# A change to a kernel

A Trainium2 kernel in raw Bass. Each change is traced through the code before it is run; then its result is given, and at the end why.

## The inputs

From the reference program:

~~~python
kernel_name = 'mk_perceiver_d1_seqx_r2_b5b8dc'
~~~

The reference program's inputs, by name, type and shape:

~~~text
x: float32 [2, 128, 2048]
ctx_4096: float32 [2, 2048, 2048]
L0_xattn_x1_scale: float32 [1]
L0_xattn_x1_zp: float32 [1]
L0_xattn_x2_scale: float32 [1]
L0_xattn_x2_zp: float32 [1]
L0_attn_Wq: float32 [2048, 2048]
L0_attn_Wkv: float32 [2048, 128]
L0_attn_Wo: float32 [2048, 2048]
L0_ffn_qweight: int32 [256, 2048]
L0_ffn_qzeros: int32 [16, 256]
L0_ffn_scales: float32 [16, 2048]
L0_ffn_bias: float32 [2048]
~~~

## The kernel

This version passes the check below. Parts that the changes do not touch are left out, as marked.

~~~python
import numpy as np
import concourse.bass as bass
from concourse import mybir
from contextlib import ExitStack
F32 = mybir.dt.float32
F32R = mybir.dt.float32r
BF16 = mybir.dt.bfloat16
U8 = mybir.dt.uint8
U16 = mybir.dt.uint16
I32 = mybir.dt.int32
ALU = mybir.AluOpType
ACT = mybir.ActivationFunctionType
AXX = mybir.AxisListType.X
P = 128
B = 2
D = 2048
KT = D // P
CH = 512
NCH = D // CH
HEADS = 32
DH = D // HEADS
GRP = 4
PAIRS = KT // GRP
UNITS = B * GRP
EPS = 1e-5
QSHIFT = 128.0
MASKED = -3.0e38
RING = 4
Q8 = 8
BITS = 4
GROUPSIZE = 128
QROWS = D * BITS // 32
HALVES = QROWS // P
PACK = 32 // BITS
PER_GROUP = GROUPSIZE // PACK
CTX_TILES = B * KT
GROUPS = D // GROUPSIZE
NPAIR = KT // 2
CBLK = 32
W_Q, W_O, W_F, W_END = 0, 16, 32, 48
USED = list(range(W_O + 3)) + [W_O + 4, W_O + 3] + list(range(W_O + 5, W_END))
def slot_of(w):
    return w % RING if w < W_O else (w - W_O) % (RING + 1)
def before_in_slot(w):
    if w < W_O + RING:
        return w - RING
    return W_O - 1 if w == W_O + RING else w - RING - 1
def slopes():
    start = 2.0 ** (-2.0 ** (-(np.log2(HEADS) - 3)))
    return [float(np.float32(start ** (i + 1))) for i in range(HEADS)]
def perceiver(nc, x, ctx_in, s1, z1, s2, z2, wq, wkv, wo, qweight, qzeros, scales, bias, out):
    ctx_tiles = ctx_in.rearrange("b (t p) n -> (b t) p n", p=P)
    wq_rows = wq.rearrange("(p t) n -> p t n", t=KT)
    wkv_rows = wkv.rearrange("(p t) n -> p t n", t=KT)
    wo_rows = wo.rearrange("(t p) n -> p t n", p=P)
    with ExitStack() as ec:
        def sb(name, shape, dt):
            return ec.enter_context(nc.sbuf_tensor(name, shape, dt))
        def sem(name):
            return ec.enter_context(nc.semaphore(name))
        resid = sb("resid", [P, B, D], F32)
        work = sb("work", [P, B, D], F32)
        with nc.sbuf_tensor("nib_pad", [P, D], F32), nc.sbuf_tensor("nib_a", [P, D], F32) as nib_a:
            pass
        xt_hi = sb("xt_hi", [P, KT, B * P], F32R)
        with nc.sbuf_tensor("raw_fifth", [P, D], F32) as raw_fifth, nc.sbuf_tensor("corr_r", [P, D], F32R) as corr_r:
            pass
        xt_lo = sb("xt_lo", [P, KT, B * P], F32R)
        w_hi = sb("w_hi", [P, RING, D], F32R)
        with nc.sbuf_tensor("raw", [P, RING, D], F32) as raw:
            pass
        w_lo = sb("w_lo", [P, RING, D], F32R)
        with nc.sbuf_tensor("scale", [P, HALVES, D], F32) as scale:
            pass
        alibi = sb("alibi", [P, GRP, 2 * PAIRS, P], F32)
        with nc.sbuf_tensor("a16", [P, B, D], BF16) as a16, nc.sbuf_tensor("a8", [P, B, D], U8) as a8:
            pass
        with nc.sbuf_tensor("kv_pad", [P, D], F32), nc.sbuf_tensor("kv_raw", [P, D], F32) as kv_raw:
            pass
        hd_hi = sb("hd_hi", [P, KT, B * P], F32R)
        with nc.sbuf_tensor("at", [P, KT, B * P], BF16) as at, nc.sbuf_tensor("q16", [P, 2, D], BF16) as q16:
            pass
        hd_lo = sb("hd_lo", [P, KT, B * P], F32R)
        with nc.sbuf_tensor("q8", [P, Q8, D], U8) as q8:
            pass
        with nc.sbuf_tensor("packed", [P, HALVES, D], I32) as packed:
            pass
        qt_hi = sb("qt_hi", [P, B, PAIRS, P], F32R)
        qt_lo = sb("qt_lo", [P, B, PAIRS, P], F32R)
        prob_t = sb("prob_t", [P, 2, 2 * CH], F32)
        with nc.sbuf_tensor("sel", [P, NCH, P], F32) as sel:
            pass
        with nc.sbuf_tensor("scale_hi", [P, HALVES, D], BF16) as scale_hi:
            pass
        k_split = sb("k_split", [P, 2, B, 2, P], F32R)
        sb("scale_end", [P, D // 2], F32)
        kv_t = sb("kv_t", [P, B * P], F32)
        k_t = sb("k_t", [P, B * P], F32)
        v_rows = sb("v_rows", [P, B, DH], F32)
        ident = sb("ident", [P, P], F32)
        ident16 = sb("ident16", [P, P], BF16)
        ones16 = sb("ones16", [P, P], BF16)
        group_of = sb("group_of", [P, HALVES, P], F32R)
        rsum = sb("rsum", [P, B * P], F32R)
        prm_row = sb("prm_row", [1, 4], F32)
        one_cols = sb("one_cols", [1, P], F32)
        prm = sb("prm", [P, 4], F32)
        inv = sb("inv", [P, 4], F32)
        dif = sb("dif", [P, 4], F32)
        ss = sb("ss", [P, 1], F32)
        kdd = sb("kdd", [P, 1], F32)
        rowsum = sb("rowsum", [P, B], F32)
        rowterm = sb("rowterm", [P, B], F32)
        warm = sb("warm", [P, 1], F32)
        eps_col = sb("eps_col", [P, 1], F32)
        stats = sb("stats", [P, B, NCH, 6], F32)
        mv = sb("mv", [P, B, 2], F32)
        var4 = sb("var4", [P, B], F32)
        sd2 = sb("sd2", [P, B], F32)
        nt = sb("nt", [P, 2], F32)
        rstd = sb("rstd", [P, B], F32)
        neg_mx = sb("neg_mx", [P, 2, 8], F32)
        den = sb("den", [P, 2, 8], F32)
        rden = sb("rden", [P, 2, 8], F32)
        part_lo = sb("part_lo", [P, 2], F32)
        one_row = sb("one_row", [P, 1], F32)
        q_rows_at = [work[:, 0, 0:CH], work[:, 0, CH:2 * CH]]
        colsum_at = work[:, 0, 2 * CH:3 * CH]
        prob_slots = [work[:, 1, 0:D // 2], work[:, 1, D // 2:D], work[:, 0, D // 2:D]]
        corr = work[:, 0]
        corr_z = work[:, 1]
        nib_slots = [nib_a[:], work[:, 0], work[:, 1]]
        zraw = kv_t[:].bitcast(I32)
        rsum_t = k_t[:]
        rtmp = kv_t[:]
        kv_hi_t = hd_hi[:].rearrange("p k m -> p (k m)")[:, 0:D]
        kv_lo_t = hd_hi[:].rearrange("p k m -> p (k m)")[:, D:2 * D]
        alibi_flat = alibi[:].rearrange("p g h k -> p g (h k)")
        hi_slots = [w_hi[:, s] for s in range(RING)] + [xt_hi[:].rearrange("p k m -> p (k m)")[:, 0:D]]
        lo_slots = [w_lo[:, s] for s in range(RING)] + [xt_lo[:].rearrange("p k m -> p (k m)")[:, 0:D]]
        raw_slots = [raw[:, s] for s in range(RING)] + [raw_fifth[:]]
        bank = ec.enter_context(nc.psum_tensor("bank", [P, 8, CH], F32))
        x_loaded = [sem(f"x_loaded{b}") for b in range(B)]
        prm_loaded = sem("prm_loaded")
        prm_spread = sem("prm_spread")
        wkv_loaded = sem("wkv_loaded")
        ctx_loaded = [sem(f"ctx_loaded{s}") for s in range(RING)]
        w_loaded = [sem(f"w_loaded{s}") for s in range(RING + 1)]
        packed_loaded = sem("packed_loaded")
        scales_loaded = sem("scales_loaded")
        corr_loaded = sem("corr_loaded")
        bias_loaded = sem("bias_loaded")
        k_dup = sem("k_dup")
        k_zero = sem("k_zero")
        k_hi_set = sem("k_hi_set")
        k_lo_set = sem("k_lo_set")
        stored = sem("stored")
        idents_set = sem("idents_set")
        eps_set = sem("eps_set")
        pool_step = sem("pool_step")
        alibi_set = sem("alibi_set")
        dve_step = sem("dve_step")
        prm_set = sem("prm_set")
        var_set = sem("var_set")
        sd_set = sem("sd_set")
        a16_set = sem("a16_set")
        norm1 = sem("norm1")
        a8_set = sem("a8_set")
        at_done = sem("at_done")
        at_set = sem("at_set")
        ctx_q = sem("ctx_q")
        ctx_c = sem("ctx_c")
        ctx_mm = sem("ctx_mm")
        sel_zero = sem("sel_zero")
        sel_set = sem("sel_set")
        colsum_out = sem("colsum_out")
        ctx_done = sem("ctx_done")
        resid1 = sem("resid1")
        norm_set = sem("norm_set")
        tr_done = sem("tr_done")
        hi_out = sem("hi_out")
        lo_out = sem("lo_out")
        w_hi_set = sem("w_hi_set")
        w_lo_set = sem("w_lo_set")
        f_hi_set = sem("f_hi_set")
        f_lo_set = sem("f_lo_set")
        kv_hi_set = sem("kv_hi_set")
        kv_lo_set = sem("kv_lo_set")
        w_used = sem("w_used")
        q_done = sem("q_done")
        kv_done = sem("kv_done")
        kv_out = sem("kv_out")
        vt_done = sem("vt_done")
        v_out = sem("v_out")
        q_out = sem("q_out")
        qt_done = sem("qt_done")
        qt_hi_out = sem("qt_hi_out")
        qt_lo_out = sem("qt_lo_out")
        score_done = sem("score_done")
        score_out = sem("score_out")
        mx_set = sem("mx_set")
        exp_done = sem("exp_done")
        prob_set = sem("prob_set")
        pt_done = sem("pt_done")
        pt_out_act = sem("pt_out_act")
        pt_out_dve = sem("pt_out_dve")
        av_done = sem("av_done")
        masks_set = sem("masks_set")
        corr_zero = sem("corr_zero")
        corr_set = sem("corr_set")
        corr_hi = sem("corr_hi")
        corr_split = sem("corr_split")
        nib_set = sem("nib_set")
        scale_set = sem("scale_set")
        d8_set = sem("d8_set")
        rs_done = sem("rs_done")
        rs_set = sem("rs_set")
        rs_out = sem("rs_out")
        o_done = sem("o_done")
        resid2 = sem("resid2")
        ffn_done = sem("ffn_done")
        final_set = sem("final_set")
        block = ec.enter_context(nc.Block())
        COLSUM_BANK = (4, 3)
        AT_BANK = 6
        Q_BANK = (0, 4)
        QT_BANK, SCORE_BANK, PROB_BANK, HEADS_BANK = 1, 2, 5, 7
        O_BANK = ((0, 4), (1, 2), (0, 4), (6, 7))
        def tr_bank(n, g):
            if n == 0:
                return g % 3
            return 1 + g % 3 if n == 1 else 4 * (n % B) + g
        def nibble_values(m, e):
            return nib_slots[m % 3].bitcast(BF16).rearrange("p (n e) -> p n e", e=2)[:, :, e]
        def arrivals(w):
            return 16 * sum(slot_of(v) == slot_of(w) for v in range(w + 1))
        def slot_free(engine, w):
            if w >= RING:
                engine.wait_ge(w_used, USED.index(before_in_slot(w)) + 1)
        def attention_over(engine):
            engine.wait_ge(lo_out, 4 * B + UNITS)
        @block.sync
        def _(sp):
            for i, p in enumerate((s1, z1, s2, z2)):
                sp.dma_start(prm_row[0:1, i:i + 1], p.unsqueeze(0)).then_inc(prm_loaded, 16)
            sp.dma_start(resid[:, 0, :], x[0]).then_inc(x_loaded[0], 16)
            for s in range(RING):
                sp.dma_start(raw[:, s, :], ctx_tiles[s]).then_inc(ctx_loaded[s], 16)
            sp.dma_start(resid[:, 1, :], x[1]).then_inc(x_loaded[1], 16)
            for i in range(RING, CTX_TILES):
                if i == KT + 6:
                    sp.wait_ge(a16_set, 2)
                    sp.dma_start(kv_raw[:].rearrange("p (t n) -> p t n", t=KT), wkv_rows).then_inc(wkv_loaded, 16)
                sp.wait_ge(ctx_q, i - RING + 1)
                sp.dma_start(raw[:, i % RING, :], ctx_tiles[i]).then_inc(ctx_loaded[i % RING], 16)
            def load_granule(rows, base, w):
                slot_free(sp, w)
                n, kq = divmod(w - base, 4)
                sp.dma_start(raw_slots[slot_of(w)].rearrange("p (t n) -> p t n", t=4),
                             rows[:, 4 * kq:4 * kq + 4, n * CH:(n + 1) * CH]).then_inc(w_loaded[slot_of(w)], 16)
            for w in range(W_Q, W_O):
                if w < RING:
                    sp.wait_ge(ctx_q, CTX_TILES - RING + w + 1)
                load_granule(wq_rows, W_Q, w)
            for w in range(W_O, W_O + 8):
                load_granule(wo_rows, W_O, w)
            attention_over(sp)
            sp.wait_ge(corr_zero, 1)
            for blk in range(3):
                r = slice(CBLK * blk, CBLK * blk + GROUPS)
                sp.dma_start(zraw[r, :], qzeros).then_inc(corr_loaded, 16)
                sp.dma_start(corr[r, :], scales).then_inc(corr_loaded, 16)
            for w in range(W_O + 8, W_F):
                load_granule(wo_rows, W_O, w)
                if w - W_O in (8, 9):
                    h = w - W_O - 8
                    for i in range(GROUPS // HALVES):
                        g = h * (GROUPS // HALVES) + i
                        sp.dma_start(scale[i * PER_GROUP:(i + 1) * PER_GROUP, h, :],
                                     scales[g:g + 1, :].to_broadcast([PER_GROUP, D])).then_inc(scales_loaded, 16)
                if w - W_O in (10, 11):
                    h = w - W_O - 10
                    sp.dma_start(packed[:, h, :], qweight[h * P:(h + 1) * P, :]).then_inc(packed_loaded, 16)
                if w - W_O == 11:
                    sp.wait_ge(corr_set, 1)
                    for blk in range(2):
                        sp.dma_start(corr[CBLK * blk + GROUPS:CBLK * blk + GROUPS + 1, :],
                                     bias.unsqueeze(0)).then_inc(bias_loaded, 16)
            for b in range(B):
                for n in range(NCH):
                    c = slice(n * CH, (n + 1) * CH)
                    sp.wait_ge(final_set, NCH * b + n + 1)
                    sp.dma_start(out[b, :, c], resid[:, b, c]).then_inc(stored, 16)
            sp.wait_ge(stored, 16 * B * NCH)
        @block.gpsimd
        def _(pool):
            steps = [0]
            def link(ins):
                steps[0] += 1
                ins.then_inc(pool_step, 1)
                pool.wait_ge(pool_step, steps[0])
            nc.gpsimd.memset(one_cols[:], 1.0).then_inc(idents_set, 1)
            nc.gpsimd.memset(eps_col[:], EPS / 4).then_inc(eps_set, 1)
            link(nc.gpsimd.memset(ident16[:], 0.0))
            nc.gpsimd.affine_select(out=ident16[:], in_=ident16[:], compare_op=ALU.not_equal, fill=1.0, base=0,
                                    pattern=[[-1, P]], channel_multiplier=1).then_inc(idents_set, 1)
            nc.gpsimd.memset(ones16[:], 1.0).then_inc(idents_set, 1)
            link(nc.gpsimd.memset(ident[:], 0.0))
            nc.gpsimd.affine_select(out=ident[:], in_=ident[:], compare_op=ALU.not_equal, fill=1.0, base=0,
                                    pattern=[[-1, P]], channel_multiplier=1).then_inc(idents_set, 1)
            kq = kv_t[:, 0:P]
            link(nc.gpsimd.iota(kv_t[:, P:2 * P].bitcast(I32), pattern=[[1, P]], base=0, channel_multiplier=-1))
            link(nc.gpsimd.tensor_copy(kq, kv_t[:, P:2 * P].bitcast(I32)))
            link(nc.gpsimd.affine_select(out=kq, in_=kq, compare_op=ALU.is_ge, fill=MASKED, base=0,
                                         pattern=[[-1, P]], channel_multiplier=1))
            sl = slopes()
            for h in range(HEADS):
                g, r = divmod(h, 2 * PAIRS)
                last = nc.gpsimd.tensor_scalar(alibi[:, g, r, :], kq, sl[h], None, ALU.mult)
            last.then_inc(alibi_set, 1)
            pool.wait_ge(alibi_set, 1)
            wide = kv_t[:].rearrange("p (h c) -> p h c", h=HALVES)
            link(nc.gpsimd.memset(wide, 0.0))
            for h in range(HALVES):
                for blk in range(3):
                    c0 = CBLK * blk + h * (GROUPS // HALVES)
                    own = wide[:, h, c0:c0 + GROUPS // HALVES]
                    link(nc.gpsimd.memset(own, 1.0))
                    link(nc.gpsimd.affine_select(out=own, in_=own, compare_op=ALU.is_ge, fill=0.0, base=0,
                                                 pattern=[[-PER_GROUP, GROUPS // HALVES]], channel_multiplier=1))
                    link(nc.gpsimd.affine_select(out=own, in_=own, compare_op=ALU.is_ge, fill=0.0,
                                                 base=PER_GROUP - 1, pattern=[[PER_GROUP, GROUPS // HALVES]],
                                                 channel_multiplier=-1))
            nc.gpsimd.tensor_copy(group_of[:], wide).then_inc(masks_set, 1)
            link(nc.gpsimd.memset(part_lo[:], 0.0))
            link(nc.gpsimd.memset(part_lo[CBLK:2 * CBLK, 0:1], -1.0))
            link(nc.gpsimd.memset(part_lo[2 * CBLK:3 * CBLK, 1:2], -1.0))
            link(nc.gpsimd.memset(one_row[:], 0.0))
            for blk in range(2):
                pool.wait_ge(masks_set, 1 + blk)
                nc.gpsimd.affine_select(out=one_row[:], in_=one_row[:], compare_op=ALU.not_equal, fill=1.0,
                                        base=-(CBLK * blk + GROUPS), pattern=[[0, 1]],
                                        channel_multiplier=1).then_inc(masks_set, 1)
            pool.wait_ge(ctx_done, B * NCH)
            nc.gpsimd.memset(k_split[:].bitcast(F32), 0.0).then_inc(k_zero, 1)
            attention_over(pool)
            link(nc.gpsimd.memset(zraw.bitcast(F32), 0.0))
            nc.gpsimd.memset(corr, 0.0).then_inc(corr_zero, 1)
        @block.scalar
        def _(act):
            def sqrt_of(n):
                b = n % B
                act.wait_ge(var_set, n + 1)
                nc.scalar.activation(sd2[:, b:b + 1], mv[:, b, 1:2], ACT.Sqrt, bias=eps_col[:],
                                     scale=0.25).then_inc(sd_set, 1)
            def round_ctx(i):
                act.wait_ge(ctx_loaded[i % RING], 16 * (i // RING + 1))
                if i >= Q8:
                    act.wait_ge(ctx_c, i - Q8 + 1)
                nc.scalar.activation(q8[:, i % Q8], raw[:, i % RING, :], ACT.Identity, bias=prm[:, 3:4],
                                     scale=inv[:, 2:3]).then_inc(ctx_q, 1)
            def quantise_rows(b):
                act.wait_ge(norm1, b + 1)
                nc.scalar.activation(a8[:, b], work[:, b, :], ACT.Identity, bias=prm[:, 1:2],
                                     scale=inv[:, 0:1]).then_inc(a8_set, 1)
            def upper(n, g):
                b = n % B
                to = xt_hi if n < B else hd_hi
                act.wait_ge(tr_done, 4 * n + g + 1)
                nc.scalar.activation(to[:, 4 * g:4 * g + 4, b * P:(b + 1) * P],
                                     bank[:, tr_bank(n, g), :].rearrange("p (t m) -> p t m", t=4),
                                     ACT.Copy).then_inc(hi_out, 1)
            def upper_w(w):
                s = slot_of(w)
                act.wait_ge(w_loaded[s], arrivals(w))
                nc.scalar.activation(hi_slots[s], raw_slots[s], ACT.Copy).then_inc(w_hi_set, 1)
            def q_rows(u):
                n, b = divmod(u, B)
                if b == 0:
                    act.wait_ge(q_done, n + 1)
                else:
                    act.wait_ge(w_used, USED.index(W_Q + 4 * n + 3) + 1)
                if u >= 2:
                    act.wait_ge(qt_done, u - 1)
                nc.scalar.activation(q_rows_at[u % 2], bank[:, Q_BANK[u % B], :], ACT.Copy).then_inc(q_out, 1)
            def q_t_hi(u):
                act.wait_ge(qt_done, u + 1)
                if u >= 2:
                    act.wait_ge(score_done, u - 1)
                nc.scalar.activation(qt_hi[:, u % B], bank[:, QT_BANK, :].rearrange("p (t m) -> p t m", t=4),
                                     ACT.Copy).then_inc(qt_hi_out, 1)
            def exps(u):
                act.wait_ge(mx_set, u + 1)
                prob = prob_slots[u % 3]
                for h in range(2 * PAIRS):
                    c = slice(h * P, (h + 1) * P)
                    ins = nc.scalar.activation(prob[:, c], prob[:, c], ACT.Exp, scale=-1.0,
                                               bias=neg_mx[:, u % 2, h:h + 1], accum_out=den[:, u % 2, h:h + 1])
                ins.then_inc(exp_done, 1)
            def probs_t_out(u):
                act.wait_ge(pt_done, 2 * u + 1)
                if u >= 2:
                    act.wait_ge(av_done, u - 1)
                nc.scalar.activation(prob_t[:, u % 2, 0:CH], bank[:, PROB_BANK, :], ACT.Copy).then_inc(pt_out_act, 1)
            def heads_hi(u):
                g, b = divmod(u, B)
                act.wait_ge(av_done, u + 1)
                nc.scalar.activation(hd_hi[:, 4 * g:4 * g + 4, b * P:(b + 1) * P],
                                     bank[:, HEADS_BANK, :].rearrange("p (t m) -> p t m", t=4),
                                     ACT.Copy).then_inc(hi_out, 1)
# ... lines 411 to 482 left out
            def less_eight(m):
                act.wait_ge(nib_set, m + 1)
                values = nib_slots[m % 3]
                nc.scalar.activation(values.bitcast(BF16), values.bitcast(U16), ACT.Copy,
                                     bias=-8.0).then_inc(d8_set, 1)
            for w in range(W_O + 6, W_O + 14):
                upper_w(w)
            act.wait_ge(bias_loaded, 16 * 2)
            nc.scalar.activation(corr_r[:], corr, ACT.Copy).then_inc(corr_hi, 1)
            upper_w(W_O + 14)
            upper_w(W_O + 15)
            less_eight(0)
            sqrt_of(4)
# ... lines 496 to 502 left out
            nc.scalar.activation(rsum_t.bitcast(F32R), bank[:, 7, 0:B * P], ACT.Identity,
                                 bias=one_row[:]).then_inc(rs_set, 1)
            for m in range(2, NPAIR):
                less_eight(m)
        @block.vector
        def _(dve):
            steps = [0]
            def link(ins):
                steps[0] += 1
                ins.then_inc(dve_step, 1)
                dve.wait_ge(dve_step, steps[0])
            def moments(b, ins):
                link(ins)
                nc.vector.bn_aggr(mv[:, b, :], stats[:, b].rearrange("p c s -> p (c s)")).then_inc(var_set, 1)
            def stats_of(b, n):
                return nc.vector.bn_stats(stats[:, b, n, :], resid[:, b, n * CH:(n + 1) * CH])
            def reciprocal_sd(n):
                b = n % B
                dve.wait_ge(var_set, n + 1)
                nc.vector.tensor_scalar(var4[:, b:b + 1], mv[:, b, 1:2], 0.25, EPS / 4, ALU.mult, ALU.add)
                dve.wait_ge(sd_set, n + 1)
                link(nc.vector.reciprocal(nt[:, 0:1], sd2[:, b:b + 1]))
                link(nc.vector.scalar_tensor_tensor(out=nt[:, 1:2], in0=nt[:, 0:1], scalar=var4[:, b:b + 1],
                                                    in1=sd2[:, b:b + 1], op0=ALU.mult, op1=ALU.add))
                link(nc.vector.reciprocal(rstd[:, b:b + 1], nt[:, 1:2]))
            def normalise(b):
                return nc.vector.tensor_scalar(work[:, b, :], resid[:, b, :], mv[:, b, 0:1], rstd[:, b:b + 1],
                                               ALU.subtract, ALU.mult)
            def remainder(n, g):
                b = n % B
                hi, lo = (xt_hi, xt_lo) if n < B else (hd_hi, hd_lo)
                dve.wait_ge(hi_out, 4 * n + g + 1 + (0 if n < B else UNITS))
                nc.vector.tensor_tensor(lo[:, 4 * g:4 * g + 4, b * P:(b + 1) * P],
                                        bank[:, tr_bank(n, g), :].rearrange("p (t m) -> p t m", t=4),
                                        hi[:, 4 * g:4 * g + 4, b * P:(b + 1) * P].bitcast(F32),
                                        ALU.subtract).then_inc(lo_out, 1)
            def remainder_w(w):
                s = slot_of(w)
                dve.wait_ge(w_hi_set, w + 1)
                nc.vector.tensor_tensor(lo_slots[s], raw_slots[s], hi_slots[s].bitcast(F32),
                                        ALU.subtract).then_inc(w_lo_set, 1)
# ... lines 544 to 549 left out
            def selector():
                dve.wait_ge(prm_set, 1)
                nc.vector.memset(sel[:], 0.0).then_inc(sel_zero, 1)
                dve.wait_ge(sel_zero, 1)
                for n in range(NCH):
                    r = slice(P // NCH * n, P // NCH * n + 1)
                    ins = nc.vector.tensor_scalar(sel[r, n, :], sel[r, n, :], dif[r, 1:2], None, ALU.add)
                ins.then_inc(sel_set, 1)
            def first_moments(b):
                dve.wait_ge(x_loaded[b], 16)
                for n in range(NCH):
                    ins = stats_of(b, n)
                moments(b, ins)
            def normalise_first(b):
                reciprocal_sd(b)
                normalise(b).then_inc(norm1, 1)
            def shift_first(b):
                dve.wait_ge(a8_set, b + 1)
                nc.vector.tensor_scalar(a16[:, b, :], a8[:, b, :], -QSHIFT, None, ALU.add, ALU.add,
                                        accum_out=rowsum[:, b:b + 1]).then_inc(a16_set, 1)
                dve.wait_ge(a16_set, b + 1)
            def add_row_term(b):
                link(nc.vector.tensor_scalar(rowterm[:, b:b + 1], rowsum[:, b:b + 1], dif[:, 3:4], kdd[:],
                                             ALU.mult, ALU.add))
                link(nc.vector.tensor_scalar(rowterm[:, b:b + 1], rowterm[:, b:b + 1], ss[:], None, ALU.mult))
                link(nc.vector.tensor_scalar(resid[:, b, :], resid[:, b, :], rowterm[:, b:b + 1], None, ALU.add))
            def first_t_out(b):
                dve.wait_ge(at_done, b + 1)
                for h in range(2):
                    nc.vector.tensor_copy(at[:, 8 * h:8 * h + 8, b * P:(b + 1) * P],
                                          bank[:, AT_BANK + h, :].bitcast(BF16).rearrange("p (t m) -> p t m", t=8)
                                          ).then_inc(at_set, 1)
            def convert_ctx(i):
                dve.wait_ge(ctx_q, i + 1)
                if i >= 2:
                    dve.wait_ge(ctx_mm, i - 1)
                nc.vector.tensor_scalar(q16[:, i % 2], q8[:, i % Q8], -QSHIFT, None, ALU.add).then_inc(ctx_c, 1)
            def colsums(b):
                dve.wait_ge(ctx_mm, KT * (b + 1))
                if b == 1:
                    dve.wait_ge(tr_done, 4)
                nc.vector.tensor_copy(colsum_at, bank[:, COLSUM_BANK[b], :]).then_inc(colsum_out, 1)
            def first_residual(b, n):
                c = slice(n * CH, (n + 1) * CH)
                dve.wait_ge(ctx_done, NCH * b + n + 1)
                nc.vector.scalar_tensor_tensor(out=resid[:, b, c], in0=bank[:, 4 * b + n, :], scalar=ss[:],
                                               in1=resid[:, b, c], op0=ALU.mult, op1=ALU.add).then_inc(resid1, 1)
                dve.wait_ge(resid1, NCH * b + n + 1)
                return stats_of(b, n)
# ... lines 599 to 634 left out
                convert_ctx(KT + i)
            for g in range(4):
                remainder(0, g)
                if g < 3:
                    convert_ctx(KT + 8 + g)
            for i in range(11, 14):
                convert_ctx(KT + i)
            dve.wait_ge(kv_hi_set, 1)
            nc.vector.tensor_tensor(kv_lo_t, kv_raw[:], kv_hi_t.bitcast(F32), ALU.subtract).then_inc(kv_lo_set, 1)
            convert_ctx(KT + 14)
            convert_ctx(KT + 15)
            colsums(1)
            remainder_w(0)
            for n in range(NCH):
                ins = first_residual(1, n)
            moments(1, ins)
            remainder_w(1)
            reciprocal_sd(3)
            normalise(1).then_inc(norm_set, 1)
            remainder_w(2)
            for g in range(4):
                remainder(1, g)
            remainder_w(3)
            remainder_w(4)
            dve.wait_ge(kv_done, 1)
            dve.wait_ge(masks_set, 1)
            nc.vector.tensor_copy(kv_t[:], bank[:, HEADS_BANK, 0:B * P]).then_inc(kv_out, 1)
            dve.wait_ge(vt_done, 1)
            nc.vector.tensor_copy(v_rows[:], bank[:, HEADS_BANK, B * P:B * P + B * DH].rearrange("p (b d) -> p b d", b=B)
                                  ).then_inc(v_out, 1)
            dve.wait_ge(k_hi_set, 2)
            for a in range(2):
                half = slice(a * DH, (a + 1) * DH)
                nc.vector.tensor_tensor(k_split[half, 1, :, a, :],
                                        k_t[half, :].rearrange("p (b k) -> p b k", b=B),
                                        k_split[half, 0, :, a, :].bitcast(F32),
                                        ALU.subtract).then_inc(k_lo_set, 1)
            remainder_w(5)
            def q_t_lo(u):
                dve.wait_ge(qt_hi_out, u + 1)
                nc.vector.tensor_tensor(qt_lo[:, u % B], bank[:, QT_BANK, :].rearrange("p (t m) -> p t m", t=4),
                                        qt_hi[:, u % B].bitcast(F32), ALU.subtract).then_inc(qt_lo_out, 1)
            def biased_scores(u):
                g = u // B
                prob = prob_slots[u % 3]
                dve.wait_ge(score_done, u + 1)
                if u >= 3:
                    dve.wait_ge(pt_done, 2 * (u - 2))
                if u == 0:
                    dve.wait_ge(alibi_set, 1)
                for a in range(2):
                    ins = nc.vector.scalar_tensor_tensor(out=prob[:, a * CH:(a + 1) * CH],
                                                         in0=bank[:, SCORE_BANK + a, :], scalar=-DH ** -0.5,
                                                         in1=alibi_flat[:, g, a * CH:(a + 1) * CH],
                                                         op0=ALU.mult, op1=ALU.subtract)
                ins.then_inc(score_out, 1)
            def maxima(u):
                dve.wait_ge(score_out, u + 1)
                nc.vector.tensor_reduce(neg_mx[:, u % 2, :], prob_slots[u % 3].rearrange("p (h k) -> p h k", k=P), AXX,
                                        ALU.min).then_inc(mx_set, 1)
            def over_sum(u):
                dve.wait_ge(exp_done, u + 1)
                link(nc.vector.reciprocal(rden[:, u % 2, :], den[:, u % 2, :]))
                heads = prob_slots[u % 3].rearrange("p (h k) -> p h k", k=P)
                nc.vector.tensor_tensor(heads, heads, rden[:, u % 2, :].unsqueeze(2).to_broadcast([P, 2 * PAIRS, P]),
                                        ALU.mult).then_inc(prob_set, 1)
            def probs_t_out(u):
                dve.wait_ge(pt_done, 2 * u + 2)
                if u >= 2:
                    dve.wait_ge(av_done, u - 1)
                nc.vector.tensor_copy(prob_t[:, u % 2, CH:2 * CH], bank[:, PROB_BANK + 1, :]).then_inc(pt_out_dve, 1)
            def heads_lo(u):
                g, b = divmod(u, B)
                dve.wait_ge(hi_out, 4 * B + u + 1)
                nc.vector.tensor_tensor(hd_lo[:, 4 * g:4 * g + 4, b * P:(b + 1) * P],
                                        bank[:, HEADS_BANK, :].rearrange("p (t m) -> p t m", t=4),
                                        hd_hi[:, 4 * g:4 * g + 4, b * P:(b + 1) * P].bitcast(F32),
                                        ALU.subtract).then_inc(lo_out, 1)
            for n in range(1, NCH + 1):
                ua, ub = 2 * n - 2, 2 * n - 1
                if n >= 2:
                    heads_lo(ua - 1)
                q_t_lo(ua)
                remainder_w(4 * n + 2)
                q_t_lo(ub)
                biased_scores(ua)
                maxima(ua)
                remainder_w(4 * n + 3)
                biased_scores(ub)
                maxima(ub)
                over_sum(ua)
                remainder_w(4 * n + 4)
                probs_t_out(ua)
                over_sum(ub)
                remainder_w(4 * n + 5)
                heads_lo(ua)
                probs_t_out(ub)
            heads_lo(UNITS - 1)
            def second_residual(n, b):
                c = slice(n * CH, (n + 1) * CH)
                if b == 0:
                    dve.wait_ge(o_done, n + 1)
                else:
                    dve.wait_ge(w_used, USED.index(W_O + 4 * n + 3) + 1)
                nc.vector.tensor_tensor(resid[:, b, c], bank[:, O_BANK[n][b], :], resid[:, b, c],
                                        ALU.add).then_inc(resid2, 1)
                dve.wait_ge(resid2, B * n + b + 1)
                return stats_of(b, n)
            def nibbles(m):
                h, s = divmod(m, 4)
                dve.wait_ge(packed_loaded, 16 * (h + 1))
                if m == 1:
                    dve.wait_ge(tr_done, 4 * 3)
                elif m == 2:
                    dve.wait_ge(tr_done, 4 * 4)
                elif m >= 3:
                    dve.wait_ge(f_lo_set, 2 * (m - 3) + 2)
                nc.vector.tensor_scalar(nib_slots[m % 3].bitcast(I32), packed[:, h, :], BITS * s, 0x000F000F,
                                        ALU.logical_shift_right, ALU.bitwise_and).then_inc(nib_set, 1)
            def ffn_upper(j):
                m, e = divmod(j, 2)
                dve.wait_ge(d8_set, m + 1)
                slot_free(dve, W_F + j)
                nc.vector.tensor_tensor(hi_slots[slot_of(W_F + j)], nibble_values(m, e), scale_hi[:, m // 4, :],
                                        ALU.mult).then_inc(f_hi_set, 1)
            def ffn_lower(j):
                m, e = divmod(j, 2)
                nc.vector.tensor_tensor(lo_slots[slot_of(W_F + j)], nibble_values(m, e), scale[:, m // 4, :],
                                        ALU.mult).then_inc(f_lo_set, 1)
            second_residual(0, 0)
            remainder_w(W_O + 6)
            second_residual(0, 1)
            remainder_w(W_O + 7)
            dve.wait_ge(corr_loaded, 16 * 6)
            rows = slice(0, 3 * CBLK)
            zi = corr_z[rows, :].bitcast(I32)
            for j in range(PACK):
                ins = nc.vector.tensor_scalar(zi.rearrange("p (n j) -> p n j", j=PACK)[:, :, j], zraw[rows, :],
                                              BITS * j, 15, ALU.logical_shift_right, ALU.bitwise_and)
            link(ins)
            remainder_w(W_O + 8)
            link(nc.vector.tensor_scalar(corr_z[rows, :], zi, -1.0, 7.0, ALU.mult, ALU.add))
            nc.vector.tensor_tensor(corr[rows, :], corr[rows, :], corr_z[rows, :], ALU.mult).then_inc(corr_set, 1)
            remainder_w(W_O + 9)
            second_residual(1, 0)
            second_residual(1, 1)
            for h in range(HALVES):
                remainder_w(W_O + 10 + h)
                dve.wait_ge(scales_loaded, 16 * (GROUPS // HALVES) * (h + 1))
                link(nc.vector.tensor_copy(scale_hi[:, h], scale[:, h]))
                nc.vector.tensor_tensor(scale[:, h], scale[:, h], scale_hi[:, h], ALU.subtract).then_inc(scale_set, 1)
            remainder_w(W_O + 12)
            nibbles(0)
            remainder_w(W_O + 13)
            second_residual(2, 0)
            second_residual(2, 1)
            remainder_w(W_O + 14)
            dve.wait_ge(corr_hi, 1)
            nc.vector.scalar_tensor_tensor(out=corr_r[:], in0=corr_r[:].bitcast(F32), scalar=part_lo[:, 0:1],
                                           in1=corr, op0=ALU.mult, op1=ALU.add).then_inc(corr_split, 1)
            remainder_w(W_O + 15)
            dve.wait_ge(scale_set, HALVES)
            ffn_upper(0)
            ffn_lower(0)
            moments(0, second_residual(3, 0))
            reciprocal_sd(4)
            dve.wait_ge(corr_split, 1)
            normalise(0).then_inc(norm_set, 1)
            ffn_upper(1)
            for g in range(4):
                remainder(2, g)
            nibbles(1)
            ffn_lower(1)
            moments(1, second_residual(3, 1))
            reciprocal_sd(5)
            normalise(1).then_inc(norm_set, 1)
            ffn_upper(2)
            for g in range(4):
                remainder(3, g)
            ffn_lower(2)
            nibbles(2)
            dve.wait_ge(rs_set, 1)
            link(nc.vector.tensor_scalar(rtmp, bank[:, 7, 0:B * P], one_row[:], None, ALU.add))
            nc.vector.scalar_tensor_tensor(out=rsum[:], in0=rsum_t, scalar=part_lo[:, 1:2], in1=rtmp,
                                           op0=ALU.mult, op1=ALU.add).then_inc(rs_out, 1)
            for j in range(3, KT):
                ffn_upper(j)
                ffn_lower(j)
                if j % 2 == 0 and 3 <= j // 2 + 1 < NPAIR:
                    nibbles(j // 2 + 1)
            for b in range(B):
                for n in range(NCH):
                    c = slice(n * CH, (n + 1) * CH)
                    dve.wait_ge(ffn_done, NCH * b + n + 1)
                    nc.vector.tensor_tensor(resid[:, b, c], bank[:, 4 * b + n, :], resid[:, b, c],
                                            ALU.add).then_inc(final_set, 1)
        @block.tensor
        def _(pe):
            mm = nc.tensor.matmul
            def first_transposes(b):
                pe.wait_ge(a16_set, b + 1)
                for k in range(KT):
                    ins = nc.tensor.transpose(bank[:, AT_BANK + k // 8, :].bitcast(BF16)[:, (k % 8) * P:(k % 8 + 1) * P],
                                              a16[:, b, k * P:(k + 1) * P], ident16[:])
                ins.then_inc(at_done, 1)
            def ctx_tile(b, k):
                i = KT * b + k
                start, stop = k == 0, k == KT - 1
                pe.wait_ge(ctx_c, i + 1)
                for n in range(NCH):
                    mm(bank[:, 4 * b + n, :], at[:, k, b * P:(b + 1) * P], q16[:, i % 2, n * CH:(n + 1) * CH],
                       start=start, stop=False)
                if start and b == 1:
                    pe.wait_ge(resid1, NCH)
                for n in range(NCH):
                    r = P // NCH * n
                    ins = mm(bank[r:r + P // NCH, COLSUM_BANK[b], :], ones16[:, 0:P // NCH],
                             q16[:, i % 2, n * CH:(n + 1) * CH], start=start, stop=stop)
                ins.then_inc(ctx_mm, 1)
            def zero_point(b):
                pe.wait_ge(colsum_out, b + 1)
                for n in range(NCH):
                    mm(bank[:, 4 * b + n, :], sel[:, n, :], colsum_at, start=False,
                       stop=True).then_inc(ctx_done, 1)
            def transposes(n):
                b = n % B
                pe.wait_ge(norm_set, n + 1)
                for t in range(KT):
                    g = t // 4
                    if n < B:
                        rows = work[:, b, :].rearrange("m (p t) -> m t p", t=KT)[:, t, :]
                    else:
                        h, r = divmod(t, PACK)
                        j = r // 2 + 4 * (r % 2)
                        rows = work[:, b, :].rearrange("m (h p j) -> m h j p", h=HALVES, j=PACK)[:, h, j, :]
                    if n < B and t == 12:
                        pe.wait_ge(lo_out, 4 * n + 1)
                    if n == 1 and t == 0:
                        pe.wait_ge(colsum_out, B)
                    ins = nc.tensor.transpose(bank[:, tr_bank(n, g), (t % 4) * P:(t % 4 + 1) * P], rows, ident[:])
                    if t % 4 == 3:
                        ins.then_inc(tr_done, 1)
            def three_products(out_bank, x_hi, x_lo, w, c, first, last):
                hi, lo = hi_slots[slot_of(w)], lo_slots[slot_of(w)]
                mm(bank[:, out_bank, :], x_hi, hi[:, c], start=first, stop=False)
                mm(bank[:, out_bank, :], x_hi, lo[:, c], start=False, stop=False)
                return mm(bank[:, out_bank, :], x_lo, hi[:, c], start=False, stop=last)
            def q_granule(w, b):
                n, kq = divmod(w - W_Q, 4)
                pe.wait_ge(w_lo_set, w + 1)
                if n == 0:
                    pe.wait_ge(lo_out, 4 * (b + 1))
                    if b == 1:
                        pe.wait_ge(resid1, B * NCH)
                elif kq == 0:
                    pe.wait_ge(q_out, B * (n - 1) + b + 1)
                for t in range(4):
                    k, m = 4 * kq + t, slice(b * P, (b + 1) * P)
                    ins = three_products(Q_BANK[b], xt_hi[:, k, m], xt_lo[:, k, m], w, slice(t * CH, (t + 1) * CH),
                                         k == 0, k == KT - 1)
                if b == B - 1:
                    ins.then_inc(w_used, 1)
                elif kq == 3:
                    ins.then_inc(q_done, 1)
            def keys_values():
                pe.wait_ge(kv_lo_set, 1)
                pe.wait_ge(lo_out, 8)
                pe.wait_ge(resid1, B * NCH)
                for k in range(KT):
                    c = slice(k * P, (k + 1) * P)
                    for left, right, first, last in ((kv_hi_t, xt_hi, True, False), (kv_hi_t, xt_lo, False, False),
                                                     (kv_lo_t, xt_hi, False, True)):
                        ins = mm(bank[:, HEADS_BANK, 0:B * P], left[:, c], right[:, k, :],
                                 start=first and k == 0, stop=last and k == KT - 1)
                ins.then_inc(kv_done, 1)
            def value_rows():
                pe.wait_ge(kv_out, 1)
                for b in range(B):
                    ins = nc.tensor.transpose(bank[:, HEADS_BANK, B * P + b * DH:B * P + (b + 1) * DH],
                                              kv_t[DH:P, b * P:(b + 1) * P], ident[DH:P, DH:P])
                ins.then_inc(vt_done, 1)
            def q_transposes(u):
                pe.wait_ge(q_out, u + 1)
                if u == 0:
                    pe.wait_ge(lo_out, 4 * B)
                else:
                    pe.wait_ge(qt_lo_out, u)
                for t in range(4):
                    ins = nc.tensor.transpose(bank[:, QT_BANK, t * P:(t + 1) * P],
                                              q_rows_at[u % 2][:, t * P:(t + 1) * P], ident[:])
                ins.then_inc(qt_done, 1)
# ... lines 926 to 939 left out
            def probs_t(u):
                pe.wait_ge(prob_set, u + 1)
                if u >= 1:
                    pe.wait_ge(pt_out_act, u)
                    pe.wait_ge(pt_out_dve, u)
                for a in range(2):
                    for t in range(PAIRS):
                        h = a * PAIRS + t
                        ins = nc.tensor.transpose(bank[:, PROB_BANK + a, t * P:(t + 1) * P],
                                                  prob_slots[u % 3][:, h * P:(h + 1) * P], ident[:])
                    ins.then_inc(pt_done, 1)
            def attend(u):
                pe.wait_ge(pt_out_act, u + 1)
                pe.wait_ge(pt_out_dve, u + 1)
                if u == 0:
                    pe.wait_ge(v_out, 1)
                else:
                    pe.wait_ge(lo_out, 4 * B + u)
                for a in range(2):
                    ins = mm(bank[a * DH:(a + 1) * DH, HEADS_BANK, :], v_rows[:, u % B, :],
                             prob_t[:, u % 2, :].rearrange("p (t a q) -> p a t q", t=PAIRS, a=2)[:, a],
                             start=True, stop=True)
                ins.then_inc(av_done, 1)
            def o_granule(i, b):
                n, kq = divmod(i, 4)
                w = W_O + i
                pe.wait_ge(w_lo_set, w + 1)
                if n == 0:
# ... lines 968 to 984 left out
            def row_sums():
                pe.wait_ge(masks_set, 3)
                pe.wait_ge(lo_out, 4 * B + UNITS + 8)
                for k in range(KT):
                    for part in (hd_hi, hd_lo):
                        ins = mm(bank[:, 7, 0:B * P], group_of[:, k // PACK, :], part[:, k, :],
                                 start=k == 0 and part is hd_hi, stop=k == KT - 1 and part is hd_lo)
                ins.then_inc(rs_done, 1)
            def f_granule(j, b):
                w, m = W_F + j, slice(b * P, (b + 1) * P)
                hi, lo = hi_slots[slot_of(w)], lo_slots[slot_of(w)]
                pe.wait_ge(f_hi_set, j + 1)
# ... lines 997 to 1008 left out
            def correction():
                for b in range(B):
                    for n in range(NCH):
                        mm(bank[:, 4 * b + n, :], rsum[:, b * P:(b + 1) * P], corr_r[:, n * CH:(n + 1) * CH],
                           start=False, stop=False)
# ... lines 1014 to 1110 left out
_INS = ['x', 'ctx_4096', 'L0_xattn_x1_scale', 'L0_xattn_x1_zp', 'L0_xattn_x2_scale', 'L0_xattn_x2_zp',
        'L0_attn_Wq', 'L0_attn_Wkv', 'L0_attn_Wo', 'L0_ffn_qweight', 'L0_ffn_qzeros', 'L0_ffn_scales', 'L0_ffn_bias']
def kernel(**inputs):
# ... lines 1114 to 1119 left out
    for name in _INS:
        a = _np.ascontiguousarray(inputs[name])
        arrays[f"in_{name}"] = a
        args.append(nc.dram_tensor(f"in_{name}", a.shape, _mybir.dt.from_np(a.dtype), kind="ExternalInput").ap())
    args.append(nc.dram_tensor("out_x", (B, P, D), _mybir.dt.float32, kind="ExternalOutput").ap())
# ... lines 1125 to 1128 left out
~~~

## The check

Each version is built for the chip and then run in the instruction-level simulator with its race detector on. The run must end, and the outputs must be finite and agree with the reference within bounds. A version can fail by a data race, a semaphore race, a deadlock, NaN or inf, wrong values, a read of memory that it has not written, or a refusal by the build. The simulator fills memory that was never written with NaN and refuses most reads of bytes that still belong to an earlier tile.

## Change 1, to the kernel above

~~~diff
--- before.py
+++ after.py
@@ -146,8 +146,8 @@
         wkv_loaded = sem("wkv_loaded")
         ctx_loaded = [sem(f"ctx_loaded{s}") for s in range(RING)]
         w_loaded = [sem(f"w_loaded{s}") for s in range(RING + 1)]
-        packed_loaded = sem("packed_loaded")
-        scales_loaded = sem("scales_loaded")
+        packed_loaded = [sem(f"packed_loaded{h}") for h in range(HALVES)]
+        scales_loaded = [sem(f"scales_loaded{h}") for h in range(HALVES)]
         corr_loaded = sem("corr_loaded")
         bias_loaded = sem("bias_loaded")
         k_dup = sem("k_dup")
@@ -262,7 +262,7 @@
                 if w < RING:
                     sp.wait_ge(ctx_q, CTX_TILES - RING + w + 1)
                 load_granule(wq_rows, W_Q, w)
-            for w in range(W_O, W_O + 8):
+            for w in range(W_O, W_O + 11):
                 load_granule(wo_rows, W_O, w)
             attention_over(sp)
             sp.wait_ge(corr_zero, 1)
@@ -270,22 +270,21 @@
                 r = slice(CBLK * blk, CBLK * blk + GROUPS)
                 sp.dma_start(zraw[r, :], qzeros).then_inc(corr_loaded, 16)
                 sp.dma_start(corr[r, :], scales).then_inc(corr_loaded, 16)
-            for w in range(W_O + 8, W_F):
-                load_granule(wo_rows, W_O, w)
-                if w - W_O in (8, 9):
-                    h = w - W_O - 8
-                    for i in range(GROUPS // HALVES):
-                        g = h * (GROUPS // HALVES) + i
-                        sp.dma_start(scale[i * PER_GROUP:(i + 1) * PER_GROUP, h, :],
-                                     scales[g:g + 1, :].to_broadcast([PER_GROUP, D])).then_inc(scales_loaded, 16)
-                if w - W_O in (10, 11):
-                    h = w - W_O - 10
-                    sp.dma_start(packed[:, h, :], qweight[h * P:(h + 1) * P, :]).then_inc(packed_loaded, 16)
-                if w - W_O == 11:
-                    sp.wait_ge(corr_set, 1)
-                    for blk in range(2):
-                        sp.dma_start(corr[CBLK * blk + GROUPS:CBLK * blk + GROUPS + 1, :],
-                                     bias.unsqueeze(0)).then_inc(bias_loaded, 16)
+            for h in range(HALVES):
+                load_granule(wo_rows, W_O, W_O + 11 + h)
+                for i in range(GROUPS // HALVES):
+                    g = h * (GROUPS // HALVES) + i
+                    sp.dma_start(scale[i * PER_GROUP:(i + 1) * PER_GROUP, h, :],
+                                 scales[g:g + 1, :].to_broadcast([PER_GROUP, D])).then_inc(scales_loaded[h], 16)
+            load_granule(wo_rows, W_O, W_O + 13)
+            sp.dma_start(packed[:, 0, :], qweight[0:P, :]).then_inc(packed_loaded[0], 16)
+            sp.wait_ge(corr_set, 1)
+            for blk in range(2):
+                sp.dma_start(corr[CBLK * blk + GROUPS:CBLK * blk + GROUPS + 1, :],
+                             bias.unsqueeze(0)).then_inc(bias_loaded, 16)
+            load_granule(wo_rows, W_O, W_O + 14)
+            load_granule(wo_rows, W_O, W_O + 15)
+            sp.dma_start(packed[:, 1, :], qweight[P:2 * P, :]).then_inc(packed_loaded[1], 16)
             for b in range(B):
                 for n in range(NCH):
                     c = slice(n * CH, (n + 1) * CH)
@@ -742,7 +741,7 @@
                 return stats_of(b, n)
             def nibbles(m):
                 h, s = divmod(m, 4)
-                dve.wait_ge(packed_loaded, 16 * (h + 1))
+                dve.wait_ge(packed_loaded[h], 16)
                 if m == 1:
                     dve.wait_ge(tr_done, 4 * 3)
                 elif m == 2:
@@ -764,7 +763,8 @@
             second_residual(0, 0)
             remainder_w(W_O + 6)
             second_residual(0, 1)
-            remainder_w(W_O + 7)
+            for i in range(7, 11):
+                remainder_w(W_O + i)
             dve.wait_ge(corr_loaded, 16 * 6)
             rows = slice(0, 3 * CBLK)
             zi = corr_z[rows, :].bitcast(I32)
@@ -772,20 +772,17 @@
                 ins = nc.vector.tensor_scalar(zi.rearrange("p (n j) -> p n j", j=PACK)[:, :, j], zraw[rows, :],
                                               BITS * j, 15, ALU.logical_shift_right, ALU.bitwise_and)
             link(ins)
-            remainder_w(W_O + 8)
             link(nc.vector.tensor_scalar(corr_z[rows, :], zi, -1.0, 7.0, ALU.mult, ALU.add))
             nc.vector.tensor_tensor(corr[rows, :], corr[rows, :], corr_z[rows, :], ALU.mult).then_inc(corr_set, 1)
-            remainder_w(W_O + 9)
             second_residual(1, 0)
             second_residual(1, 1)
             for h in range(HALVES):
-                remainder_w(W_O + 10 + h)
-                dve.wait_ge(scales_loaded, 16 * (GROUPS // HALVES) * (h + 1))
+                remainder_w(W_O + 11 + h)
+                dve.wait_ge(scales_loaded[h], 16 * (GROUPS // HALVES))
                 link(nc.vector.tensor_copy(scale_hi[:, h], scale[:, h]))
                 nc.vector.tensor_tensor(scale[:, h], scale[:, h], scale_hi[:, h], ALU.subtract).then_inc(scale_set, 1)
-            remainder_w(W_O + 12)
+            remainder_w(W_O + 13)
             nibbles(0)
-            remainder_w(W_O + 13)
             second_residual(2, 0)
             second_residual(2, 1)
             remainder_w(W_O + 14)
~~~

### Trace

1. Hunks in order.
- Semaphores: `packed_loaded` and `scales_loaded` become lists of HALVES = 2.
- Sync queue: the loop before `attention_over(sp)` now covers W_O..W_O+10 instead of W_O..W_O+7. It touches raw slots 3, 4, 0 and `w_loaded[3]`, `[4]`, `[0]`.
- Sync queue, after the correction loads: W_O+11, scales half 0, W_O+12, scales half 1, W_O+13, packed half 0, the `corr_set` wait, two bias rows, W_O+14, W_O+15, packed half 1.
- Vector `nibbles`: waits on `packed_loaded[h]` for 16.
- Vector: remainders W_O+7..W_O+10 precede the `corr_loaded` wait. The calls for 8 and 9 inside the zero-point work go. The half loop uses W_O+11+h and `scales_loaded[h]`. W_O+13 precedes `nibbles(0)`.

2. Names and counts. `scales_loaded[h]` receives GROUPS // HALVES = 8 DMAs of 16, which is 128, and the wait is `16 * (GROUPS // HALVES)` = 128. `packed_loaded[0]` and `[1]` each receive one DMA, 16, and `nibbles(m)` for m = 0..3 waits on index 0, m = 4..7 on index 1. Each wait asks for the full total of its own semaphore, so no other half's partial increments can meet it. Two more semaphores on a list of about a hundred stay under the 256 on the core, of which some are reserved. Every printed use of either name is indexed.

3. Does an early load overwrite a granule still in use? `slot_of(W_O+i)` is i % 5. USED runs 0..18, 20, 19, 21, 22 and on.
- W_O+8, slot 3: before is W_O+3 = 19, index 20, so `w_used` >= 21.
- W_O+9, slot 4: before is 20, index 19, so >= 20.
- W_O+10, slot 0: before is 21, index 21, so >= 22.
`slot_free` is inside `load_granule`, so moving the call moves the wait too. Slot 4's raw bytes are the first half of `xt_lo`, where W_O+4 already sits, so no new alias is entered. `w_loaded[4]` cannot mix two flights, because the earlier granule was landed, split and used before the next DMA is issued.

4. Can the sync queue now stall before `attention_over` on something that needs the correction loads? The new demand is `w_used` >= 22, the use of W_O+5. Its remainder is `remainder_w(4 * n + 5)` at n = 4, that is 21 = W_O+5, inside the attention loop. The printed vector code owes nothing from the later loads before that. The body of `o_granule` is partly left out. Its banks for n = 1 are 1 and 2, freed by the attention units, while `second_residual(0, ...)` reads 0 and 4 and is still reached before the new remainders.

5. The vector queue is the sharper question: `corr_set` comes after remainders 7, 8, 9, 10, which need their loads.
- W_O+7: load waits for W_O+2, used.
- W_O+8: waits for W_O+3; `second_residual(0, 1)` already waits `w_used` 21, the same count.
- W_O+9: count 20, already met.
- W_O+10: needs W_O+5 used, whose split is complete by step 4.
All are issued ahead of `attention_over` and of any `corr_set` wait. ScalarE converts `range(W_O + 6, W_O + 14)` in that order without waiting for the bias in between. No ring forms.

6. Then the vector queue waits `corr_loaded` 96: three blocks times two DMAs times 16. Those DMAs follow `corr_zero`, a GpSimd step that depends on `lo_out` 16, met by `heads_lo(UNITS - 1)`. `corr_set` follows, with no granule beyond 10 required. The sync queue reaches its `corr_set` wait after W_O+13:
- W_O+11 needs W_O+6 used, and its remainder precedes `second_residual(0, 1)`.
- W_O+12 needs W_O+7, remainder done.
- W_O+13 needs W_O+8, an n = 2 granule on banks 0 and 4, which `second_residual(0, 0)` and `(0, 1)` have drained.
None of these depends on a remainder queued behind data that the sync queue has yet to issue.

7. Tail. The half loop wants W_O+11 with scales 0, then W_O+12 with scales 1, in issue order. Remainder W_O+13, then `nibbles(0)` wants packed half 0, issued before the `corr_set` wait, which is met. `second_residual(2, *)` needs W_O+8..W_O+11, all split. W_O+14 and W_O+15 wait for W_O+9 and W_O+10. ScalarE waits `bias_loaded` 32 after `upper_w(W_O + 13)`; both bias rows are issued before W_O+14. Packed half 1 is issued after W_O+15 and first needed at `nibbles(4)`, in the FFN loop.

8. Aliases of the moved bulk loads. `scale` lies on `alibi` (16 KiB each). `packed` half 0 lies on `qt_hi` and `qt_lo`, half 1 on `prob_t`. All these loads remain after `attention_over(sp)`, so the scores and value products are over. `scale_hi` lies on `k_split` and `scale_end`, and its writer is still behind the same waits. `nibbles(0)` writes `nib_a`, the second half of `xt_hi`, outside the fifth slot's first half.

9. Do the removed remainders expose a dependence in the zero-point work? `link(ins)` holds the queue until the eighth extraction completes, and VectorE is strict FIFO by the Trainium skill's tensor engine page. The next `link` covers `corr_z` before the product. The remainders were not the fence. The bias rows are written only after `corr_set`, and ScalarE reads `corr` only after both land.

10. Weighing: `w_hi_set` and `w_lo_set` are still incremented in ascending granule order, 7..10, 11, 12, 13, 14, 15, so the thresholds keep their meaning. The riskiest new access is the early DMA of W_O+10 into slot 0, closed by `engine.wait_ge(w_used, USED.index(before_in_slot(w)) + 1)`. The residual doubt is the unprinted part of `o_granule` and the PE order. The forecast is a pass.

Verdict before the run: it passes the check (chance of passing: 88 in 100).

### Result

The version passed the check. It also gave the right result on a Trainium2 chip.

## Why change 1 passed

A near version failed with a semaphore race:

~~~text
SemaphoreRace: DVE (I-1213) waits for semaphore $115 scales_loaded >= 128, which can be met by SP (I-184) (incremented it to 16), SP (I-185) (incremented it to 32), SP (I-186) (incremented it to 48), SP (I-187) (incremented it to 64), SP (I-188) (incremented it to 80), SP (I-189) (incremented it to 96), SP (I-190) (incremented it to 112), SP (I-191) (incremented it to 128) and also by SP (I-194) (incremented it to 144), SP (I-195) (incremented it to 160), SP (I-196) (incremented it to 176), SP (I-197) (incremented it to 192), SP (I-198) (incremented it to 208), SP (I-199) (incremented it to 224), SP (I-200) (incremented it to 240), SP (I-201) (incremented it to 256): on hardware the wait may [cut]
~~~

From that version to this one (the hunks that bear on the fault; 2 others are left out):

~~~diff
--- before.py
+++ after.py
@@ -147,6 +147,6 @@
         ctx_loaded = [sem(f"ctx_loaded{s}") for s in range(RING)]
         w_loaded = [sem(f"w_loaded{s}") for s in range(RING + 1)]
-        packed_loaded = sem("packed_loaded")
-        scales_loaded = sem("scales_loaded")
+        packed_loaded = [sem(f"packed_loaded{h}") for h in range(HALVES)]
+        scales_loaded = [sem(f"scales_loaded{h}") for h in range(HALVES)]
         corr_loaded = sem("corr_loaded")
         bias_loaded = sem("bias_loaded")
@@ -276,7 +276,7 @@
                     g = h * (GROUPS // HALVES) + i
                     sp.dma_start(scale[i * PER_GROUP:(i + 1) * PER_GROUP, h, :],
-                                 scales[g:g + 1, :].to_broadcast([PER_GROUP, D])).then_inc(scales_loaded, 16)
+                                 scales[g:g + 1, :].to_broadcast([PER_GROUP, D])).then_inc(scales_loaded[h], 16)
             load_granule(wo_rows, W_O, W_O + 13)
-            sp.dma_start(packed[:, 0, :], qweight[0:P, :]).then_inc(packed_loaded, 16)
+            sp.dma_start(packed[:, 0, :], qweight[0:P, :]).then_inc(packed_loaded[0], 16)
             sp.wait_ge(corr_set, 1)
             for blk in range(2):
@@ -779,5 +779,5 @@
             for h in range(HALVES):
                 remainder_w(W_O + 11 + h)
-                dve.wait_ge(scales_loaded, 16 * (GROUPS // HALVES) * (h + 1))
+                dve.wait_ge(scales_loaded[h], 16 * (GROUPS // HALVES))
                 link(nc.vector.tensor_copy(scale_hi[:, h], scale[:, h]))
                 nc.vector.tensor_tensor(scale[:, h], scale[:, h], scale_hi[:, h], ALU.subtract).then_inc(scale_set, 1)
~~~

The easiest place to break was the wait for the first half of `scales`. Sync issues half 0's eight DMAs, then `load_granule(wo_rows, W_O, W_O + 12)`, whose `slot_free` needs only the use of W_O+7, then half 1's eight. Nothing there waits for VectorE to pass the half-0 wait, or for half 0's DMAs to land. With one semaphore, its 128 can be filled by both groups: the message lists SP I-184 to I-191 and also I-194 to I-201. Here `.then_inc(scales_loaded[h], 16)` with `dve.wait_ge(scales_loaded[h], 16 * (GROUPS // HALVES))` gives each half exactly 8 × 16 = 128.

The original kernel shared the semaphore and passed the check, likely because `remainder_w(W_O + 10)` stood before the wait and that granule was queued behind both halves. Queue order alone does not prove on a chip that the earlier DMAs have landed. The change puts `remainder_w(W_O + 11)` there, a load queued before either half.

The rule is in the message. The Trainium skill's DMA page agrees: DMAs in flight that share a semaphore can fill each other's count. It also says that each engine a DMA uses posts its own increment as its data lands, so early counting on a chip is plausible (near version on a chip: not run). `packed_loaded[h]` removes the same sharing for `packed`; the message does not name it.

The trace in hindsight. The forecast was right. Step 2 decided it: each half has its own semaphore, and 8 DMAs × 16 = 128 is that semaphore's full total. The slot counts 21, 20 and 22, the 96 of `corr_loaded`, the 16 of `lo_out` and the byte overlaps recount correctly. Step 10 ranked the early load of W_O+10 as riskiest, while the near version broke at the `scales_loaded` wait; step 2 had closed that, without showing that the reorder had removed the old protection. Steps 4 and 10 leaned on the unprinted part of `o_granule` and the PE order; the passing run settles that doubt for the simulator, and the correct chip result shows no hang there in that run.

To carry over. When DMA issue is reordered and several groups share one semaphore, check that something still proves either that the groups it counts have landed before each partial-count wait, or that the later group's increments come after that wait or after the increments it counts. If neither holds, each group needs its own semaphore and its own full total, or the wait has to ask for the full total of all the groups, as the one for `corr_loaded` does.
